# A change to a kernel

A Trainium2 kernel in raw Bass. Each change is traced through the code before it is run; then its result is given, and at the end why.

## The inputs

From the reference program:

~~~python
kernel_name = 'mk_seq_postln_d1_jaxref_r4_fa05a4'
~~~

The reference program's inputs, by name, type and shape:

~~~text
L0_attn_x: float32 [8, 1024, 256]
L0_attn_Wq: float32 [256, 256]
L0_attn_bq: float32 [256]
L0_attn_Wk: float32 [256, 256]
L0_attn_bk: float32 [256]
L0_attn_Wv: float32 [256, 256]
L0_attn_bv: float32 [256]
L0_attn_Wo: float32 [256, 256]
L0_attn_bo: float32 [256]
L0_ffn_router_w0: float32 [256, 32]
L0_ffn_wg0: float32 [32, 256, 128]
L0_ffn_wu0: float32 [32, 256, 128]
L0_ffn_wd0: float32 [32, 128, 256]
L0_ffn_router_w1: float32 [256, 32]
L0_ffn_wg1: float32 [32, 256, 128]
L0_ffn_wu1: float32 [32, 256, 128]
L0_ffn_wd1: float32 [32, 128, 256]
~~~

## The kernel

This version passes the check below. Parts that the changes do not touch are left out, as marked.

~~~python
import numpy as np
import concourse.bass as bass
from concourse import mybir
from contextlib import ExitStack
F32, BF16, I32, U32 = mybir.dt.float32, mybir.dt.bfloat16, mybir.dt.int32, mybir.dt.uint32
F32R = mybir.dt.float32r
ALU, ACT, AX = mybir.AluOpType, mybir.ActivationFunctionType, mybir.AxisListType
P = 128
L, D, H, DH = 1024, 256, 16, 16
DC = D // P
G = 4
HALF = 512
KC = L // P
UPB = H // G
STEPS = (L // HALF) * KC
SPB = UPB * STEPS
LEAD = STEPS + 10
NPART, NTERM = 2, 3
Q_RUNS, K_RUNS = ((0, 0, 1), (1, 0, 2)), ((0, 0, 2), (2, 0, 1))
ROWS = NTERM * DH
# ... lines 21 to 24 left out
NSTK = 3
NBR, NAR, NPR = 3, 2, 3
# ... lines 27 to 30 left out
NE, HID, NG, TOPK = 32, 128, 2, 2
RSQRT_SEED = 0x5F3759DF
def n_tiles(tokens):
    return (tokens * TOPK + NE * (P - 1)) // P
def const_layout(tiles):
    at, out = 0, {}
    for name, width in (("ident", P), ("tri", P), ("iota", max(tiles, P)),
                        ("scan", NG * NE * KC), ("pid", 1)):
        out[name] = (at, width)
        at += width
    return out, at
def schedule(nb):
    b_jobs, a_jobs = {}, {}
    put = lambda jobs, t, *job: jobs.setdefault(t, []).append(job)
    for b in range(nb):
# ... lines 46 to 52 stand in the diff
        for i in range(KC):
# ... lines 54 to 62 stand in the diff
QUARTER = L // QUARTERS
# ... lines 64 to 79 stand in the diff
    for t in range(first, steps_end):
        if 0 <= t < n_steps:
            for j in HEADS:
                b_no[("S", t, j)] = nb_all
                nb_all += 1
        for job in b_jobs.get(t, []):
            b_no[job] = nb_all
            nb_all += 1
        if 0 <= t + LEAD < n_steps:
            a_no[("A", t + LEAD)] = na_all
            na_all += 2
        for job in a_jobs.get(t, []):
            a_no[job] = na_all
            na_all += 1
    with ExitStack() as ctx:
        sb = lambda name, shape, dt=F32: ctx.enter_context(nc.sbuf_tensor(name + "_sb", shape, dt))
        ps = lambda name, shape: ctx.enter_context(nc.psum_tensor(name, shape, F32))
        sem = lambda name: ctx.enter_context(nc.semaphore(name))
        x_t = sb("x_t", [P, DC, L])
# ... lines 99 to 101 left out
        trig = sb("trig", [P, 2, L])
        router = sb("router", [P, DC, NG * NE])
        feat_qk = sb("feat_qk", [P, 2, L])
        feat = [feat_qk[:, i, :] for i in range(2)]
        swapped = sb("swapped", [P, L])
        parts = [sb(f"parts_{n}", [P, NPART, L]) for n in "qk"]
        x1_t = parts[0][:, :, :].rearrange("p n l -> p (n l)").rearrange("p (t c q) -> p t c q", c=DC, q=P)
        q_stack = [sb(f"q_stack{i}", [P, PAIRS_U, L]) for i in range(NSTK)]
        k_stack = [sb(f"k_stack{i}", [P, PAIRS_U, L]) for i in range(NSTK)]
# ... lines 111 to 116 left out
        o_feat = [sb(f"o_feat{i}", [P, DC, L]) for i in range(2)]
        o_den = sb("o_den", [P, DC, L])
        listed = keep["listed"]
        den = sb("den", [P, H * L // P])
# ... lines 121 to 123 left out
        logits = sb("logits", [P, KC * NG, NE])
# ... lines 125 to 129 left out
        hot = [sb(f"hot{i}", [P, NG, KC, NE], BF16) for i in range(TOPK)]
        totals, incl = (sb(n, [P, NG * NE * KC]) for n in ("totals", "incl"))
        rank_of = logits[:, :, :].rearrange("p a e -> p (a e)")
# ... lines 133 to 138 left out
        s_bfill, s_bdrain = sem("b_filled"), sem("b_drained")
        s_afill, s_adrain = sem("a_filled"), sem("a_drained")
        s_pv, s_ocp = sem("pv_done"), sem("o_copied")
        s_den = sem("den_moved")
        s_oraw = sem("o_raw_out")
        s_swap, s_parts = sem("swapped_in"), sem("parts_out")
        s_pool, s_mask = sem("pool_step"), sem("upper_parts_made")
        s_stack = [sem(f"stack_in{i}") for i in range(NSTK)]
        s_mrow = sem("max_rows_in")
        s_max, s_recip, s_norm = sem("max_parts_made"), sem("reciprocals_made"), sem("norm_step")
        s_scaled = sem("rows_scaled")
        s_top, s_route, s_rank = sem("top2_step"), sem("route_step"), sem("rank_step")
        s_x1 = sem("x1_out")
        s_eexp = sem("router_exp")
        s_blank, s_cleared = sem("blank_out"), sem("list_cleared")
        s_list = keep["s_list"]
        block = ctx.enter_context(nc.Block())
# ... lines 156 to 172 stand in the diff
            pool_no[(name, args)] = count
            count += {"split": SPLIT_STEPS, "bias_y": 1, "norm_o": 2 * DC, "choose": 0, "rank_sums": 0, "list": 0}[name]
        norm_o_done = lambda b: pool_no[("norm_o", (b,))] + 2 * DC
        split_done = lambda n: pool_no[("split", divmod(n, DC))] + SPLIT_STEPS
        def rotate(eng, b, c, which):
            at = pool_no[("split", (b, c))] + 3 * which
            n = b * DC + c
            f = feat[which]
            eng.wait_ge(s_bdrain, b_no[("QK"[which], b, c, QUARTERS - 1)] + 1)
            eng.wait_ge(s_swap, 16 * 2 * (2 * n + which + 1))
            eng.tensor_tensor(f[:, :], f[:, :], trig[:, 0, :], ALU.mult).then_inc(s_pool, 1)
            eng.tensor_tensor(swapped[:, :], swapped[:, :], trig[:, 1, :], ALU.mult).then_inc(s_pool, 1)
            eng.wait_ge(s_pool, at + 2)
            eng.tensor_tensor(f[:, :], f[:, :], swapped[:, :], ALU.add).then_inc(s_pool, 1)
        def lower(eng, b, c, which):
            n = b * DC + c
            eng.wait_ge(s_mask, 2 * n + which + 1)
            if n:
                eng.wait_ge(s_parts, 16 * 2 * n)
            eng.tensor_tensor(parts[which][:, 1, :], feat[which][:, :], parts[which][:, 0, :],
                              ALU.subtract).then_inc(s_pool, 1)
        def upper(vec, b, c, which):
# ... lines 195 to 201 stand in the diff
                              ALU.bitwise_and).then_inc(s_mask, 1)
        def norm_o(eng, b):
            at = pool_no[("norm_o", (b,))]
            eng.wait_ge(s_oraw, 16 * (G + 1) * UPB * (b + 1))
            eng.wait_ge(s_den, 16 * (2 + H) * (b + 1))
            for c in range(DC):
                o = o_feat[b % 2][:, c, :]
                eng.tensor_tensor(o, o, o_den[:, c, :], ALU.mult).then_inc(s_pool, 1)
                eng.wait_ge(s_pool, at + 2 * c + 1)
                eng.tensor_scalar(o, o, bias[:, 2, c:c + 1], None, ALU.add).then_inc(s_pool, 1)
        def choose(pool, b):
            n = KC * NG
# ... lines 214 to 217 left out
            pool.tensor_scalar(keep["weight"][:, 0, :, tile], by(denom[:, :]), 0.5, None, ALU.mult).then_inc(s_route, 1)
            for kk in range(TOPK):
                pool.tensor_copy(keep["expert"][:, kk, :, tile], by(top_idx[:, :, kk])).then_inc(s_route, 1)
            pool.wait_ge(s_route, at + 5)
            pool.tensor_tensor(keep["weight"][:, 1, :, tile], by(exps[:, n * NE:]),
                               keep["weight"][:, 0, :, tile], ALU.mult).then_inc(s_route, 1)
        def rank_sums(pool, b):
# ... lines 225 to 231 left out
            pool.tensor_tensor(get(totals[:, :]), get(totals[:, :]),
                              keep["count"][:, :, :].unsqueeze(3).to_broadcast([P, NG, NE, KC]), ALU.add).then_inc(s_rank, 1)
            pool.wait_ge(s_rank, at + 4)
            pool.tensor_tensor(keep["count"][:, :, :], keep["count"][:, :, :],
# ... lines 236 to 243 left out
        def _(sp):
            sp.dma_start(x_t[:, :, :], dram["x_t"][0]).then_inc(s_xt, 16)
            for dst, src in ((w_q, "w_q"), (bias, "bias"), (w_k, "w_k"), (consts, "consts"), (trig, "trig"), (w_v, "w_v"),
                             (w_o, "w_o"), (bo_row, "bo_row"), (router, "router")):
                sp.dma_start(dst[:], dram[src][:]).then_inc(s_par, 16)
            def swap(b, c, which):
                sp.wait_ge(s_bdrain, b_no[("QK"[which], b, c, QUARTERS - 1)] + 1)
# ... lines 251 to 256 left out
            def parts_out(b, c, which):
# ... lines 258 to 261 left out
            def stack(u):
# ... lines 263 to 265 left out
                if u >= NSTK:
                    sp.wait_ge(s_bfill, b_no[("S", STEPS * (u - NSTK + 1) - 1, HEADS[-1])] + 1)
                sp.wait_ge(s_ones, 2 * NSTK)
                for stk, which, runs in ((q_stack, 0, Q_RUNS), (k_stack, 1, K_RUNS)):
                    src = dram["parts"][b * DC + c, which].rearrange("t (r j) l -> (t r) j l", j=2 * G)
                    for side in range(2):
                        head = (g % 2) * G + side
                        for term, part, n in runs:
                            lo = side * SIDE + term * DH
                            sp.dma_start(stk[u % NSTK][lo:lo + n * DH, :, :],
                                         src[part * DH:(part + n) * DH, head:head + G - 1:2, :]
                                         ).then_inc(s_stack[u % NSTK], 16)
            def max_row(u):
                sp.wait_ge(s_bdrain, b_no[("M", u)] + 1)
# ... lines 280 to 286 left out
            def o_out(u):
                b, g = divmod(u, UPB)
                sp.wait_ge(s_ocp, 2 * (u + 1))
                if g == 0 and b >= 2:
                    sp.wait_ge(s_afill, a_no[("O", b - 2, KC - 1)] + 1)
# ... lines 292 to 303 left out
            def den_out(b):
# ... lines 305 to 309 left out
                for h in range(H):
                    lo = h % (P // DH) * DH
                    sp.dma_start(o_den[lo:lo + DH, h * DH // P, :],
                                 dram["inv"][b, h:h + 1, :].to_broadcast([DH, L])).then_inc(s_den, 16)
            def blank(i):
                tiles = dram["rows"].rearrange("(t p) w -> p t w", p=P)[:, i * BLANK:min((i + 1) * BLANK, n_tiles(nb * L)), :]
                if i == 0:
                    sp.wait_ge(s_ones, 2 * NSTK + 4)
                    sp.dma_start(dram["list"].rearrange("(p a w) o -> p a (w o)", p=P, w=D),
                                 keep["blank"][:, 0:D].bitcast(I32).unsqueeze(1).to_broadcast([P, NE * nb * L // (P * D), D])
                                 ).then_inc(s_cleared, 16)
                sp.dma_start(tiles, keep["blank"][:, :].unsqueeze(1).to_broadcast([P, tiles.shape[1], D + 2])
                             ).then_inc(s_blank, 16)
            def next_x(b):
                sp.wait_ge(s_bfill, max(b_no[("K", b - 1, 1, QUARTERS - 1)], b_no[("V", b - 1, KC - 1)]) + 1)
                sp.dma_start(x_t[:, :, :], dram["x_t"][b]).then_inc(s_xt, 16)
            def residual(b):
                if b:
                    sp.wait_ge(s_x1, 16 * b)
                    sp.wait_ge(s_bfill, b_no[("T", b - 1, KC // 2 - 1)] + 1)
                sp.dma_start(y[:, :, :], dram["x"][b]).then_inc(s_y, 16)
            def x1_out(b):
                sp.wait_ge(s_scaled, KC * (b + 1))
                sp.dma_start(dram["x1"][b * L:(b + 1) * L, :].rearrange("(t p) d -> p t d", p=P),
                             y[:, :, :]).then_inc(s_x1, 16)
            turns = []
            for i in range(n_blank):
                turns.append(((i + 1) * (n_steps - 8) / (n_blank + 1) + 0.5, 9, blank, (i,)))
            for b in range(nb):
                for c in range(DC):
# ... lines 340 to 354 stand in the diff
                turns.append((STEPS * u - 6, 2, max_row, (u,)))
                turns.append((STEPS * (u + 1) + 2, 3, o_out, (u,)))
            turns.sort(key=lambda x: (x[0], x[1]))
            for _, _, transfer, args in turns:
                transfer(*args)
            sp.wait_ge(s_x1, 16 * nb)
            sp.wait_ge(s_blank, 16 * n_blank)
            sp.wait_ge(s_cleared, 16)
        @block.gpsimd
        def _(pool):
            for i in range(NSTK):
                for n, lo in enumerate((SIDE // 2, SIDE + SIDE // 2)):
# ... lines 367 to 374 left out
            pool.memset(keep["blank"][:, :], 0.0).then_inc(s_ones, 1)
            pool.wait_ge(s_ones, 2 * NSTK + 4)
            pool.wait_ge(s_par, 16 * 9)
            for _, name, args in pool_order:
# ... lines 379 to 385 left out
                elif name == "bias_y":
                    b, = args
                    pool.wait_ge(s_y, 16 * (b + 1))
                    pool.tensor_tensor(y[:, :, :], y[:, :, :], bo_row[:, :].unsqueeze(1).to_broadcast([P, KC, D]),
                                       ALU.add).then_inc(s_pool, 1)
                elif name == "norm_o" and args != (nb - 1,):
                    norm_o(pool, *args)
                elif name == "choose":
                    choose(pool, *args)
                elif name == "rank_sums":
                    rank_sums(pool, *args)
                elif name == "list":
# ... lines 398 to 404 stand in the diff
            def arrived():
                filled[0] += 1
                act.wait_ge(s_bfill, filled[0])
                return ps_b[(filled[0] - 1) % NBR]
            def features(which, b, c, q):
                src = arrived()
                if (b, c) == (0, 0):
                    act.wait_ge(s_par, 16 * 9)
                elif q == 0:
                    act.wait_ge(s_pool, split_done(b * DC + c - 1))
                act.activation(feat[which][:, q * QUARTER:(q + 1) * QUARTER], src[:, 0:QUARTER], ACT.Identity,
                               bias=bias[:, which, c:c + 1]).then_inc(s_bdrain, 1)
            def values(b, i):
                src = arrived()
                if b >= 2:
                    act.wait_ge(s_pv, SPB * (b - 1))
                act.activation(v_sb[b % 2][:, i * H * VW:(i + 1) * H * VW].rearrange("p (h d) -> p h d", d=VW)[:, :, 0:DH],
                               src[:, 0:D].rearrange("p (h d) -> p h d", d=DH), ACT.Copy).then_inc(s_bdrain, 1)
            def columns(b, i):
# ... lines 424 to 430 stand in the diff
                src = arrived()
                if u:
                    act.wait_ge(s_mrow, 16 * 2 * NPART * u)
                act.activation(max_rows[:, :], src[0:G * KC * NPART, 0:P], ACT.Copy).then_inc(s_bdrain, 1)
            for t in range(first, steps_end):
                if 0 <= t < n_steps:
                    for j in HEADS:
                        src = arrived()
                        if t >= NPR:
                            act.wait_ge(s_pv, t - NPR + 1)
                        act.activation(probs[t % NPR][:, j, :], src[:, :], ACT.Exp,
                                       scale=float(DH) ** -0.5).then_inc(s_bdrain, 1)
                n = t - PV_LAG
                if 0 <= n < n_steps and n % KC == KC - 1:
                    done = n // KC
                    act.wait_ge(s_pv, n + 1)
                    if done >= 2 and done % 2 == 0:
                        act.wait_ge(s_oraw, 16 * (G + 1) * (done // 2))
                    act.activation(o_raw[:, done % 2, :], ps_o[:, :], ACT.Copy).then_inc(s_ocp, 1)
                for name, *args in b_jobs.get(t, []):
                    if name in ("Q", "K"):
                        features("QK".index(name), *args)
                    elif name == "V":
                        values(*args)
                    elif name == "T":
                        columns(*args)
# ... lines 457 to 469 stand in the diff
        def _(pe):
            b_next, a_next = [0], [0]
            def b_tile():
                n = b_next[0]
                b_next[0] += 1
                if n >= NBR:
                    pe.wait_ge(s_bdrain, n - NBR + 1)
                return ps_b[n % NBR]
            def a_tile():
                n = a_next[0]
                a_next[0] += 1
                if n >= NAR:
                    pe.wait_ge(s_adrain, n - NAR + 1)
                return ps_a[n % NAR]
            def features(which, b, c, q):
# ... lines 485 to 489 left out
                for dc in range(DC):
                    ins = pe.matmul(out[:, 0:QUARTER], w[:, dc, c * P:(c + 1) * P], x_t[:, dc, q * QUARTER:(q + 1) * QUARTER],
                                    start=dc == 0, stop=dc == DC - 1)
                ins.then_inc(s_bfill, 1)
            def values(b, i):
                out = b_tile()
                for dc in range(DC):
                    ins = pe.matmul(out[:, 0:D], x_t[:, dc, i * P:(i + 1) * P], w_v[:, dc, :],
                                    start=dc == 0, stop=dc == DC - 1)
                ins.then_inc(s_bfill, 1)
            def columns(b, i):
                out = b_tile()
                pe.wait_ge(s_scaled, KC * (b + 1))
                for a in range(2):
                    for dc in range(DC):
                        at = (a * DC + dc) * P
                        ins = pe.transpose(out[:, at:at + P], y[:, 2 * i + a, dc * P:(dc + 1) * P], con("ident"))
                ins.then_inc(s_bfill, 1)
            def maxima_rows(u):
                out = b_tile()
                pe.wait_ge(s_max, MAX_STEPS * (u + 1))
                pe.transpose(out[0:G * KC * NPART, 0:P], max_parts[:, :, :, :].rearrange("p s i n -> p (s i n)"),
                             con("ident")).then_inc(s_bfill, 1)
            def project_out(b, i):
                out = a_tile()
                pe.wait_ge(s_pool, norm_o_done(b))
                for c in range(DC):
# ... lines 517 to 528 stand in the diff
                out = a_tile()
                pe.wait_ge(s_route, ROUTE_STEPS * (b + 1))
                for half, lhs in enumerate((ones_bf, tri_bf)):
                    for kk in range(TOPK):
                        ins = pe.matmul(out[:, half, :], lhs[:, :], hot[kk][:, :, :, :].rearrange("p g t e -> p (g t e)"),
                                        start=kk == 0, stop=kk == TOPK - 1)
                ins.then_inc(s_afill, 1)
            def score_t(t, j):
                u, s = divmod(t, STEPS)
                qh, kc = divmod(s, KC)
                lo, jj = j % 2 * SIDE, j // 2
                out = b_tile()
# ... lines 541 to 545 left out
            def score(ta, side, kh, out):
                u, i = divmod(ta, STEPS)
# ... lines 548 to 551 left out
                ins = pe.matmul(out[:, kh, :], q_stack[u % NSTK][lo:lo + ROWS, jj, qt * P:(qt + 1) * P].bitcast(F32R),
                                k_stack[u % NSTK][lo:lo + ROWS, jj, kh * HALF:(kh + 1) * HALF].bitcast(F32R),
                                start=True, stop=True)
                if kh == 1:
                    ins.then_inc(s_afill, 1)
            def pv(t):
                u, s = divmod(t, STEPS)
                b, g = divmod(u, UPB)
                kc = s % KC
                pe.wait_ge(s_bdrain, b_no[("S", t, HEADS[-1])] + 1)
                if t % SPB == 0:
                    pe.wait_ge(s_bdrain, b_no[("V", b, KC - 1)] + 1)
# ... lines 564 to 566 left out
                for j in range(G):
                    at = (kc * H + g * G + j) * VW
                    ins = pe.matmul(ps_o[32 * j:32 * j + 32, :], v[:, at:at + 32], probs[t % NPR][:, j, :],
                                    start=kc == 0, stop=kc == KC - 1)
                ins.then_inc(s_pv, 1)
            pe.wait_ge(s_ones, 2 * NSTK + 3)
            pe.wait_ge(s_set, 2)
            for t in range(first, steps_end):
                ta = t + LEAD
                in_a, in_b = 0 <= ta < n_steps, 0 <= t < n_steps
                for k in range(2):
# ... lines 578 to 583 left out
                    if k == 0 and 0 <= t - PV_LAG < n_steps:
                        pv(t - PV_LAG)
                for name, *args in b_jobs.get(t, []):
# ... lines 587 to 590 left out
                    elif name == "T":
# ... lines 592 to 594 left out
                for name, *args in a_jobs.get(t, []):
                    if name == "O":
                        project_out(*args)
                    elif name == "L":
                        route(*args)
                    else:
                        count(*args)
        @block.vector
        def _(vec):
            filled = [0]
            def arrived():
                filled[0] += 1
                vec.wait_ge(s_afill, filled[0])
                return ps_a[(filled[0] - 1) % NAR]
            def add_heads(b, i):
# ... lines 610 to 618 stand in the diff
                                src[:, 0, :].rearrange("p (g t e) -> p g t e", g=NG, t=KC)).then_inc(s_rank, 1)
                vec.tensor_copy(rank_of[:, :], src[:, 1, :]).then_inc(s_adrain, 1)
            def split_max(u):
                vec.wait_ge(s_adrain, a_no[("A", STEPS * (u + 1) - 1)] + 2)
                if u:
                    vec.wait_ge(s_bfill, b_no[("M", u - 1)] + 1)
                vec.tensor_scalar(max_parts[:, :, 0, :].bitcast(I32), maxima[u % 2][:, :, :].bitcast(I32), TOP12, None,
                                  ALU.bitwise_and).then_inc(s_max, 1)
                vec.wait_ge(s_max, MAX_STEPS * u + 1)
                vec.tensor_tensor(max_parts[:, :, 1, :], maxima[u % 2][:, :, :], max_parts[:, :, 0, :],
                                  ALU.subtract).then_inc(s_max, 1)
                yield 2
            def split_upper(b, c, which):
                upper(vec, b, c, which)
                yield 0
            def recip(b):
                vec.wait_ge(s_den, 16 * ((2 + H) * b + 1))
                vec.reciprocal(den[:, :], den[:, :]).then_inc(s_recip, 1)
                yield 6
            def norm(b):
                at = NORM_STEPS * b
                vec.wait_ge(s_adrain, a_no[("O", b, KC - 1)] + 1)
                for i in range(KC):
                    vec.bn_stats(stats[:, i, :], y[:, i, :]).then_inc(s_norm, 1)
                    yield 3
                vec.wait_ge(s_norm, at + KC)
                for i in range(KC):
                    vec.bn_aggr(mean_var[:, i, :], stats[:, i, :]).then_inc(s_norm, 1)
                    yield 1
                vec.wait_ge(s_norm, at + 2 * KC)
                yield from inverse_root(vec, s_norm, at + 2 * KC, mean_var[:, :, 1], rstd, half_var, newton)
                vec.wait_ge(s_norm, at + 2 * KC + 12)
                vec.scalar_tensor_tensor(shift[:, :], mean_var[:, :, 0], -1.0, rstd[:, :], ALU.mult, ALU.mult).then_inc(s_norm, 1)
                yield 1
# ... lines 653 to 659 stand in the diff
                vec.wait_ge(s_top, at + n)
                vec.tensor_tensor(shifted[:, 0:n * NE].rearrange("p (a e) -> p a e", e=NE), logits[:, :, :],
                                  top_val[:, :, 0:1].to_broadcast([P, n, NE]), ALU.subtract).then_inc(s_top, 1)
                yield 6
                vec.tensor_tensor(shifted[:, n * NE:], top_val[:, :, 1], top_val[:, :, 0], ALU.subtract).then_inc(s_top, 1)
                yield 1
                for i in range(n):
                    vec.max_index(top_idx[:, i, :], top_val[:, i, :], logits[:, i, :]).then_inc(s_top, 1)
                    yield 1
            def route(b):
                n = KC * NG
                at = ROUTE_STEPS * b
                vec.wait_ge(s_eexp, b + 1)
                vec.tensor_reduce(denom[:, :], exps[:, 0:n * NE].rearrange("p (a e) -> p a e", e=NE), AX.X, ALU.add).then_inc(s_route, 1)
                yield 6
                vec.wait_ge(s_route, at + 1)
                vec.reciprocal(denom[:, :], denom[:, :]).then_inc(s_route, 1)
                yield 1
            def marks(b):
                tile = slice(b * KC, (b + 1) * KC)
                vec.wait_ge(s_route, ROUTE_STEPS * b + 6)
                for kk in range(TOPK):
                    vec.tensor_tensor(hot[kk][:, :, :, :],
                                      con("iota")[:, 0:NE].unsqueeze(1).unsqueeze(1).to_broadcast([P, NG, KC, NE]),
                                      keep["expert"][:, kk, :, tile].unsqueeze(3).to_broadcast([P, NG, KC, NE]),
                                      ALU.is_equal).then_inc(s_route, 1)
                    yield 6
            def ranks(b):
                at = RANK_STEPS * b
                vec.wait_ge(s_rank, at + 1)
                vec.wait_ge(s_adrain, a_no[("R", b)] + 1)
                vec.tensor_tensor_scan(incl[:, :], con("scan"), totals[:, :], 0.0, ALU.mult, ALU.add).then_inc(s_rank, 1)
                yield 6
            def ranks_of_choices(b):
                at = RANK_STEPS * b
                tile = slice(b * KC, (b + 1) * KC)
                rr = rank_of[:, :].rearrange("p (g t e) -> p g t e", g=NG, t=KC)
                ii = incl[:, :].rearrange("p (g t e) -> p g t e", g=NG, t=KC)
                vec.wait_ge(s_rank, at + 8)
                vec.tensor_reduce(keep["rank"][:, 0, :, tile], ii, AX.X, ALU.add).then_inc(s_rank, 1)
                yield 6
                vec.tensor_reduce(keep["rank"][:, 1, :, tile], rr, AX.X, ALU.add).then_inc(s_rank, 1)
                yield 6
                vec.wait_ge(s_rank, at + 10)
                if b:
                    vec.wait_ge(s_list, 16 * TOPK * KC * b)
                vec.scalar_tensor_tensor(listed[:, :, :], keep["expert"][:, :, 0, tile], float(nb * L),
                                         keep["rank"][:, :, 0, tile], ALU.mult, ALU.add).then_inc(s_rank, 1)
                yield 1
            chores = [(STEPS * u - 10, 0, split_max(u)) for u in range(n_units)]
# ... lines 710 to 719 stand in the diff
                    ready = [x for x in chores if x[0] <= t and (room > 0 or x[1] == 0)]
                    if not ready:
                        break
                    chore = min(ready, key=lambda x: (x[1] != 0, x[0]))
                    cost = next(chore[2], None)
                    if cost is None:
                        chores.remove(chore)
                    else:
                        room -= cost
            vec.wait_ge(s_par, 16 * 9)
            vec.memset(keep["count"][:, :, :], 0.0).then_inc(s_set, 1)
            vec.tensor_scalar(keep["token"][:, :], con("iota")[:, 0:nb * KC], float(P), con("pid"), ALU.mult,
# ... lines 732 to 739 left out
            for t in range(first, steps_end):
                if t == n_steps + 7:
# ... lines 742 to 744 left out
                if 0 <= ta < n_steps:
                    u, i = divmod(ta, STEPS)
                    if i == 0 and u >= 2:
                        vec.wait_ge(s_max, MAX_STEPS * (u - 1))
                    for k in range(2):
                        src = arrived()
                        vec.tensor_reduce(maxima[u % 2][:, 1 - k, i:i + 1], src[:, :, :].rearrange("p a q -> p (a q)"), AX.X,
                                          ALU.max).then_inc(s_adrain, 1)
                between(t)
                for name, *args in a_jobs.get(t, []):
                    if name == "O":
                        add_heads(*args)
                    elif name == "L":
                        take_logits(*args)
                    else:
                        take_counts(*args)
            for _, _, chore in sorted(chores, key=lambda x: x[0]):
# ... lines 762 to 782 left out
def tables(tiles):
    cols, width = const_layout(tiles)
    out = np.zeros((P, width), np.float32)
    trig = np.zeros((P, 2, L), np.float32)
    put = lambda name, v: out.__setitem__((slice(None), slice(cols[name][0], cols[name][0] + cols[name][1])), v)
    inv_freq = (np.float32(1.0) / np.float32(10000.0) ** (np.arange(0, DH, 2, dtype=np.float32) / np.float32(DH))).astype(np.float32)
    angle = (np.arange(L, dtype=np.float32)[:, None] * inv_freq[None, :]).astype(np.float32).T
# ... lines 790 to 792 left out
    put("ident", np.eye(P, dtype=np.float32))
    put("tri", np.triu(np.ones((P, P), np.float32), 1))
    put("iota", np.arange(cols["iota"][1], dtype=np.float32)[None, :])
    put("scan", (np.arange(NG * NE * KC) % KC != 0).astype(np.float32)[None, :])
    put("pid", np.arange(P, dtype=np.float32)[:, None])
    return out, trig
def host_arrays(inp, nb):
# ... lines 800 to 802 left out
    out = {
        "x_t": np.ascontiguousarray(x.transpose(0, 2, 1).reshape(nb, DC, P, L).transpose(0, 2, 1, 3)),
        "x": np.ascontiguousarray(x.reshape(nb, KC, P, D).transpose(0, 2, 1, 3)),
        "w_q": chunks(inp["attn_Wq"].T[:, by_dim]),
        "w_k": chunks(inp["attn_Wk"].T[:, by_dim]),
        "w_v": chunks(inp["attn_Wv"].T),
        "w_o": chunks(inp["attn_Wo"].T),
        "bias": np.ascontiguousarray(np.stack([inp["attn_bq"][by_dim], inp["attn_bk"][by_dim], inp["attn_bv"]])
                                     .reshape(3, DC, P).transpose(2, 0, 1)),
        "bo_row": np.ascontiguousarray(np.broadcast_to(inp["attn_bo"][None, :], (P, D))),
        "router": chunks(np.concatenate([inp["ffn_router_w0"], inp["ffn_router_w1"]], axis=1)),
    }
    out["consts"], out["trig"] = tables(n_tiles(nb * L))
    by_chunk = lambda w: w.reshape(NE, DC, P, HID).transpose(2, 0, 1, 3)
    for g in range(NG):
        out[f"w_gu{g}"] = np.ascontiguousarray(np.stack([by_chunk(inp[f"ffn_wg{g}"]), by_chunk(inp[f"ffn_wu{g}"])], axis=3))
        out[f"w_d{g}"] = np.ascontiguousarray(inp[f"ffn_wd{g}"].transpose(1, 0, 2))
    return out
def expert_phase(nc, nb, dram, keep, cols):
    tokens = nb * L
# ... lines 823 to 825 left out
    NXG, NXT, NY, NXS, NID = 6, 3, 4, 4, 11
    NC = TOPK * NXS
    ACC_STEP = 10
    CHORE = 4
    PAIRS = TOPK * TT
# ... lines 831 to 840 left out
    with ExitStack() as ctx:
        sb = lambda name, shape, dt=F32: ctx.enter_context(nc.sbuf_tensor(name + "_sb", shape, dt))
        ps = lambda name, shape: ctx.enter_context(nc.psum_tensor(name, shape, F32))
        sem = lambda name: ctx.enter_context(nc.semaphore(name))
        consts = keep["consts"]
# ... lines 846 to 850 left out
        spread = [sb(f"spread{i}", [P, TOPK, D + 2]) for i in range(NXS)]
        meta = sb("meta", [P, TT, TOPK, 2])
# ... lines 853 to 859 left out
        back = [spread[i // TOPK][:, i % TOPK, 0:D] for i in range(NC)]
        NB = min(TT, NE * DC * 2 * HID // (TOPK * D))
        last = w_gu[1][:, 0:NB * TOPK * D].rearrange("p (n k d) -> p n k d", n=NB, k=TOPK)
# ... lines 863 to 871 left out
        pos_f = sb("pos_f", [P, TOPK, TT])
        pos = sb("pos", [P, TOPK, NG, TT], I32)
# ... lines 874 to 904 left out
        s_scales, s_fin, s_out = sem("scales_ready"), sem("normalised"), keep["s_out"]
# ... lines 906 to 921 left out
        def spread_out(eng, t):
            if t >= 0:
                eng.wait_ge(s_list[t % NXS], 16 * TOPK * (t // NXS + 1))
        def load_ids(sp, n):
            if n == 0:
                sp.wait_ge(s_owner, 1)
                sp.wait_ge(keep["s_list"], 16 * TOPK * KC * nb)
# ... lines 929 to 932 left out
            sp.dma_start(ids[:, n:n + 1], dram["list"][bass.ds(at, P), :]).then_inc(s_ids[n % NID], 16)
        def load_spread(sp, t):
            spread_out(sp, t - NXS)
            sp.dma_start(spread[t % NXS][:, :, 0:D],
                         dram["x1"][t * P:(t + 1) * P, :].unsqueeze(1).to_broadcast([P, TOPK, D])).then_inc(s_xs[t % NXS], 16)
# ... lines 938 to 945 left out
        def load_last(sp, t):
            if t >= NB:
                sp.wait_ge(s_add, PAIRS + t - NB + 1)
            lo = NT * P + t * P * TOPK
            sp.dma_start(last[:, t % NB, :, :],
                         dram["y"][1][lo:lo + P * TOPK, :].rearrange("(p k) d -> p k d", k=TOPK)).then_inc(s_last[t % NB], 16)
# ... lines 952 to 959 left out
        adds = [(0, t, kk) for t in range(TT) for kk in range(TOPK)]
        @block.sync
        def _(sp):
# ... lines 963 to 969 left out
            for n in range(N):
# ... lines 971 to 988 left out
                for b in range(nb):
                    if n == NT + 2 + ACC_STEP * b:
                        if b == 0:
                            sp.wait_ge(s_gu, NT)
                        sp.dma_start(acc[:, b * KC:(b + 1) * KC, :],
                                     dram["x1"][b * L:(b + 1) * L, :].rearrange("(t p) d -> p t d", p=P)).then_inc(s_acc[b], 16)
# ... lines 995 to 998 left out
        def _(pool):
# ... lines 1000 to 1005 left out
            def spread_rows(t):
                pool.wait_ge(s_xs[t % NXS], 16 * (t // NXS + 1))
                pool.wait_ge(s_meta, t + 1)
                for kk in range(TOPK):
                    pool.indirect_dma_start(dram["rows"], bass.IndirectOffsetOnAxis(ap=pos[:, kk, 1, t:t + 1], axis=0),
                                            spread[t % NXS][:, kk, :], None).then_inc(s_list[t % NXS], 16)
# ... lines 1012 to 1015 left out
            def fetch(a):
                g, t, kk = adds[a]
# ... lines 1018 to 1023 left out
                pool.indirect_dma_start(back[a % NC], None, dram["y"][g],
                                        bass.IndirectOffsetOnAxis(ap=pos[:, kk, g, t:t + 1], axis=0)).then_inc(s_back[a % NC], 16)
            list_tokens(pool, nb - 1, dram, keep)
# ... lines 1027 to 1066 left out
        def _(pe):
# ... lines 1068 to 1070 left out
            def transpose_x(n):
# ... lines 1072 to 1077 left out
                for dc in range(DC):
                    ins = pe.transpose(ps_x[n % 2][:, dc, :], x_rows[n % NXG][:, dc * P:(dc + 1) * P], con("ident"))
                ins.then_inc(s_xt, 1)
            def gate_up(n, e):
# ... lines 1082 to 1087 left out
                for dc in range(DC):
                    ins = pe.matmul(ps_g[n % 2][:, 0:2 * HID], x_cols[n % NXT][:, dc, :],
                                    w_gu[g][:, bass.ds(e * (DC * 2 * HID) + dc * 2 * HID, 2 * HID)],
                                    start=dc == 0, stop=dc == DC - 1)
                ins.then_inc(s_gu, 1)
# ... lines 1093 to 1125 left out
        def _(vec):
            done = [0]
            def step(ins, chained=True):
                ins.then_inc(s_route, 1)
# ... lines 1130 to 1132 left out
            def positions(g):
                n = TT // POS_CUTS
                for kk in range(TOPK):
                    for i in range(POS_CUTS):
                        tiles = slice(i * n, (i + 1) * n)
                        step(vec.tensor_tensor(full[:, :, :], con("iota")[:, 0:NE].unsqueeze(1).to_broadcast([P, n, NE]),
                                               keep["expert"][:, kk, g, tiles].unsqueeze(2).to_broadcast([P, n, NE]), ALU.is_equal))
# ... lines 1140 to 1143 left out
                        step(vec.tensor_reduce(pos_f[:, kk, tiles], full[:, :, :], AX.X, ALU.add))
                        yield
                step(vec.tensor_tensor(pos_f[:, :, :], pos_f[:, :, :], keep["rank"][:, :, g, :], ALU.add))
# ... lines 1147 to 1149 left out
            def metas():
                place_t = meta[:, :, :, 0]
                step(vec.tensor_scalar(tile_id[:, 0:1], con("pid"), float(TOPK), float(NT * P), ALU.mult, ALU.add))
                for kk in range(TOPK):
                    step(vec.tensor_scalar(place_t[:, :, kk], con("iota")[:, 0:TT], float(TOPK * P), tile_id[:, 0:1],
                                           ALU.mult, ALU.add), chained=kk == TOPK - 1)
                step(vec.tensor_scalar(place_t[:, :, 1], place_t[:, :, 1], 1.0, None, ALU.add))
                step(vec.tensor_copy(meta[:, :, :, 1], keep["weight"][:, :, 1, :].rearrange("p k t -> p t k")))
# ... lines 1158 to 1162 left out
            step(vec.tensor_scalar(n_int[:, :, :], keep["count"][:, :, :], float(P - 1), None, ALU.add))
            step(vec.tensor_scalar(n_int[:, :, :], n_int[:, :, :], 7, None, ALU.arith_shift_right))
            step(vec.tensor_copy(n_fl[:, :, :], n_int[:, :, :]))
            for g in range(NG):
                ins = vec.tensor_tensor_scan(ends[:, g, :], ones_ne[:, g, :], n_fl[:, g, :], 0.0, ALU.mult, ALU.add)
                step(ins, chained=g == NG - 1)
# ... lines 1169 to 1191 left out
            chores = positions(0)
# ... lines 1193 to 1216 left out
            def add(a):
                g, t, kk = adds[a]
# ... lines 1219 to 1222 left out
                vec.scalar_tensor_tensor(acc[:, t, :], back[a % NC], keep["weight"][:, kk, g, t:t + 1], acc[:, t, :],
                                         ALU.mult, ALU.add).then_inc(s_add, 1)
            for n in range(N + 2):
                tile_work(n)
                if CHORE <= n < NT:
                    next(chores, None)
# ... lines 1229 to 1268 left out
def build(nc, nb, a):
    tokens = nb * L
    cols, width = const_layout(n_tiles(tokens))
    with ExitStack() as ctx:
        sb = lambda name, shape, dt=F32: ctx.enter_context(nc.sbuf_tensor(name + "_sb", shape, dt))
        keep = {
            "rank": sb("rank", [P, TOPK, NG, nb * KC]),
            "expert": sb("expert", [P, TOPK, NG, nb * KC]),
            "weight": sb("weight", [P, TOPK, NG, nb * KC]),
# ... lines 1278 to 1281 left out
            "listed": sb("listed", [P, TOPK, KC], I32),
# ... lines 1283 to 1285 left out
        dram = dict(a)
        dram["parts"] = nc.dram_tensor("parts_dram", [nb * DC, 2, NPART, P, L], F32, kind="Internal").ap()
        dram["den"] = nc.dram_tensor("den_dram", [nb, H, L], F32, kind="Internal").ap()
        dram["inv"] = nc.dram_tensor("inv_dram", [nb, H, L], F32, kind="Internal").ap()
        listed = n_tiles(tokens) * P
        dram["list"] = nc.dram_tensor("list_dram", [NE * tokens, 1], I32, kind="Internal").ap()
        dram["rows"] = nc.dram_tensor("rows_dram", [listed, D + 2], F32, kind="Internal").ap()
        dram["y"] = [nc.dram_tensor(f"y_dram{g}", [listed + g * tokens * TOPK, D], F32, kind="Internal").ap()
                     for g in range(NG)]
        dram["x1"] = nc.dram_tensor("x1_dram", [tokens, D], F32, kind="Internal").ap()
        attention_phase(nc, nb, dram, keep, cols)
        expert_phase(nc, nb, dram, keep, cols)
def kernel(**inputs):
# ... lines 1299 to 1305 left out
    args["out"] = nc.dram_tensor("out", (nb, L, D), F32, kind="ExternalOutput").ap()
    build(nc, nb, args)
    return run_bass_kernel_spmd(nc, [arrays], core_ids=[0]).results[0]["out"]
~~~

## The check

Each version is built for the chip and then run in the instruction-level simulator with its race detector on. The run must end, and the outputs must be finite and agree with the reference within bounds. A version can fail by a data race, a semaphore race, a deadlock, NaN or inf, wrong values, a read of memory that it has not written, or a refusal by the build. The simulator fills memory that was never written with NaN and refuses most reads of bytes that still belong to an earlier tile. The race detector takes semaphore waits and drains, with what follows from them, as order. Queue order serves between TensorE's matmuls and transposes, except in the row-tile case below; on another engine it does not order a compute instruction's write after an earlier compute instruction's read, whatever the distance. It also counts as data races, when nothing orders them, two engines on one PSUM bank and 32-partition quadrant, reads included; two matmuls from different row tiles of one tiling mode into one bank and quadrant; and two Pool instructions in which different Q7 cores both read or both write the same 16 partitions, the cores being counted from each operand's start partition. A wait on an engine's compute instruction covers its earlier compute instructions. Most reads of SBUF or PSUM bytes last written under another tensor's name are refused, padding included.

## Change 1, to the kernel above

~~~diff
--- before.py
+++ after.py
@@ -46,7 +46,7 @@
         start, end = SPB * b, SPB * (b + 1)
         for u in range(UPB):
             put(b_jobs, start + STEPS * u - 7, "M", UPB * b + u)
-        for c, at in enumerate((start - 50, start - 20)):
+        for c, at in enumerate((start - 56, start - 24)):
             for q in range(QUARTERS):
                 put(b_jobs, at + q, "Q", b, c, q)
                 put(b_jobs, at + QUARTERS + q, "K", b, c, q)
@@ -54,9 +54,9 @@
             put(b_jobs, start - 7 + i, "V", b, i)
             put(a_jobs, end + 22 + i, "O", b, i)
         for i in range(KC // 2):
-            put(b_jobs, end + 46 + i, "T", b, i)
-        put(a_jobs, end + 51, "L", b)
-        put(a_jobs, end + 72, "R", b)
+            put(b_jobs, end + 48 + i, "T", b, i)
+            put(a_jobs, end + 50 + i, "L", b, i)
+        put(a_jobs, end + 76, "R", b)
     return b_jobs, a_jobs
 BLANK = 4
 QUARTERS = 4
@@ -64,16 +64,17 @@
 HEADS = (0, 2, 1, 3)
 MAX_STEPS, NORM_STEPS, TOP_STEPS, ROUTE_STEPS, RANK_STEPS = 2, 2 * KC + 13, 2 * KC * NG + 2, 8, 11
 SPLIT_STEPS = 8
-def list_tokens(pool, b, dram, keep):
+def list_tokens(pool, b, dram, keep, pace=lambda n: None):
     for t in range(KC):
         for kk in range(TOPK):
+            pace(t * TOPK + kk)
             pool.indirect_dma_start(dram["list"], bass.IndirectOffsetOnAxis(ap=keep["listed"][:, kk, t:t + 1], axis=0),
                                     keep["token"][:, b * KC + t:b * KC + t + 1], None).then_inc(keep["s_list"], 16)
 def attention_phase(nc, nb, dram, keep, cols):
     b_jobs, a_jobs = schedule(nb)
     n_steps = SPB * nb
     first = min(b_jobs)
-    steps_end = n_steps + 82
+    steps_end = n_steps + 86
     n_units = UPB * nb
     n_blank = -(-n_tiles(nb * L) // BLANK)
     b_no, a_no, nb_all, na_all = {}, {}, 0, 0
@@ -156,17 +157,17 @@
         consts = keep["consts"]
         con = lambda name: consts[:, cols[name][0]:cols[name][0] + cols[name][1]]
         pool_no = {}
-        k_step = lambda b, c: SPB * b + (-42, -12)[c]
+        k_step = lambda b, c: SPB * b + (-48, -16)[c]
         pool_order = []
         for b in range(nb):
             for c in range(DC):
                 pool_order.append((k_step(b, c), "split", (b, c)))
-            pool_order.append((SPB * b + 54, "bias_y", (b,)))
+            pool_order.append((SPB * b + 57, "bias_y", (b,)))
             pool_order.append((SPB * (b + 1) + 8, "norm_o", (b,)))
-            pool_order.append((SPB * (b + 1) + 66, "choose", (b,)))
-            pool_order.append((SPB * (b + 1) + 74, "rank_sums", (b,)))
+            pool_order.append((SPB * (b + 1) + 69, "choose", (b,)))
+            pool_order.append((SPB * (b + 1) + 78, "rank_sums", (b,)))
             if b < nb - 1:
-                pool_order.append((SPB * (b + 2) + 32, "list", (b,)))
+                pool_order.append((SPB * (b + 2) + 27, "list", (b,)))
         pool_order.sort(key=lambda x: x[0])
         count = 0
         for _, name, args in pool_order:
@@ -195,7 +196,7 @@
             n = b * DC + c
             vec.wait_ge(s_pool, pool_no[("split", (b, c))] + 3 * (which + 1))
             if which == 0 and c == 1 and b >= 2:
-                vec.wait_ge(s_afill, a_no[("L", b - 2)] + 1)
+                vec.wait_ge(s_afill, a_no[("L", b - 2, KC // 2 - 1)] + 1)
             if n:
                 vec.wait_ge(s_parts, 16 * 2 * n)
             vec.tensor_scalar(parts[which][:, 0, :].bitcast(I32), feat[which][:, :].bitcast(I32), TOP12, None,
@@ -340,15 +341,15 @@
                     t = k_step(b, c)
                     turns.append((t + 1, 0, swap, (b, c, 0)))
                     turns.append((t + 3, 0, swap, (b, c, 1)))
-                    turns.append((t + 9, 0, parts_out, (b, c, 0)))
-                    turns.append((t + 10, 0, parts_out, (b, c, 1)))
+                    turns.append((t + 13, 0, parts_out, (b, c, 0)))
+                    turns.append((t + 14, 0, parts_out, (b, c, 1)))
                     for g in (2 * c, 2 * c + 1):
                         u = UPB * b + g
-                        turns.append((max(t + 11, STEPS * (u - 2) + 1), 1, stack, (u,)))
-                turns.append((SPB * b + 52, 4, residual, (b,)))
+                        turns.append((max(t + 15, STEPS * (u - 2) + 1), 1, stack, (u,)))
+                turns.append((SPB * b + 54, 4, residual, (b,)))
                 turns.append((SPB * (b + 1) + 3, 4, den_in, (b,)))
                 turns.append((SPB * (b + 1) + 6, 4, den_out, (b,)))
-                turns.append((SPB * (b + 1) + 47, 5, x1_out, (b,)))
+                turns.append((SPB * (b + 1) + 48, 5, x1_out, (b,)))
                 if b + 1 < nb:
                     turns.append((SPB * b + 3, 6, next_x, (b + 1,)))
             for u in range(n_units):
@@ -398,7 +399,9 @@
                     b, = args
                     pool.wait_ge(s_rank, RANK_STEPS * (b + 1))
                     pool.wait_ge(s_cleared, 16)
-                    list_tokens(pool, b, dram, keep)
+                    after = SPB * (b + 2) + 26
+                    list_tokens(pool, b, dram, keep,
+                                lambda n: pool.wait_ge(s_pv, min(after + n, n_steps)))
         @block.scalar
         def _(act):
             filled = [0]
@@ -424,7 +427,7 @@
                 src = arrived()
                 act.wait_ge(s_parts, 16 * 2 * min((b + 2) * DC + 1, nb * DC))
                 if i == 0 and b == nb - 1:
-                    act.wait_ge(s_afill, a_no[("L", b - 1)] + 1)
+                    act.wait_ge(s_afill, a_no[("L", b - 1, KC // 2 - 1)] + 1)
                 act.activation(x1_t[:, 2 * i:2 * i + 2, :, :], src[:, :].rearrange("p (a b c) -> p a b c", a=2, b=DC),
                                ACT.Copy).then_inc(s_bdrain, 1)
             def maxima_rows(u):
@@ -457,13 +460,13 @@
                     else:
                         maxima_rows(*args)
                 for b in range(nb):
-                    i = t - SPB * (b + 1) - 42
+                    i = t - SPB * (b + 1) - 43
                     if 0 <= i < KC // 2:
                         act.wait_ge(s_norm, NORM_STEPS * (b + 1))
                         for a in (2 * i, 2 * i + 1):
                             act.activation(y[:, a, :], y[:, a, :], ACT.Identity, bias=shift[:, a:a + 1],
                                            scale=rstd[:, a:a + 1]).then_inc(s_scaled, 1)
-                    if t == SPB * (b + 1) + 63:
+                    if t == SPB * (b + 1) + 67:
                         act.wait_ge(s_top, TOP_STEPS * (b + 1))
                         act.activation(exps[:, :], shifted[:, :], ACT.Exp).then_inc(s_eexp, 1)
         @block.tensor
@@ -517,12 +520,12 @@
                     ins = pe.matmul(out[:, 0, 0:D], o_feat[b % 2][:, c, i * P:(i + 1) * P], w_o[:, c, :],
                                     start=c == 0, stop=c == DC - 1)
                 ins.then_inc(s_afill, 1)
-            def route(b):
+            def route(b, i):
                 out = a_tile()
-                pe.wait_ge(s_bdrain, b_no[("T", b, KC // 2 - 1)] + 1)
-                for i in range(KC):
+                pe.wait_ge(s_bdrain, b_no[("T", b, i)] + 1)
+                for a in range(2):
                     for dc in range(DC):
-                        ins = pe.matmul(out[:, 0, i * NG * NE:(i + 1) * NG * NE], x1_t[:, i, dc, :], router[:, dc, :],
+                        ins = pe.matmul(out[:, 0, a * NG * NE:(a + 1) * NG * NE], x1_t[:, 2 * i + a, dc, :], router[:, dc, :],
                                         start=dc == 0, stop=dc == DC - 1)
                 ins.then_inc(s_afill, 1)
             def count(b):
@@ -610,9 +613,11 @@
                 src = arrived()
                 vec.wait_ge(s_pool, pool_no[("bias_y", (b,))] + 1)
                 vec.tensor_tensor(y[:, i, :], src[:, 0, 0:D], y[:, i, :], ALU.add).then_inc(s_adrain, 1)
-            def take_logits(b):
+            def take_logits(b, i):
                 src = arrived()
-                vec.tensor_copy(logits[:, :, :], src[:, 0, :].rearrange("p (a e) -> p a e", e=NE)).then_inc(s_adrain, 1)
+                n = 2 * NG * NE
+                vec.tensor_copy(logits[:, 2 * NG * i:2 * NG * (i + 1), :],
+                                src[:, 0, 0:n].rearrange("p (a e) -> p a e", e=NE)).then_inc(s_adrain, 1)
             def take_counts(b):
                 src = arrived()
                 vec.tensor_copy(totals[:, :].rearrange("p (g e t) -> p g t e", g=NG, t=KC),
@@ -653,7 +658,7 @@
             def top2(b):
                 n = KC * NG
                 at = TOP_STEPS * b
-                vec.wait_ge(s_adrain, a_no[("L", b)] + 1)
+                vec.wait_ge(s_adrain, a_no[("L", b, KC // 2 - 1)] + 1)
                 for i in range(n):
                     vec.max(top_val[:, i, :], logits[:, i, :]).then_inc(s_top, 1)
                     yield 1
@@ -710,10 +715,10 @@
             for b in range(nb):
                 for c in range(DC):
                     if b or c:
-                        chores += [(k_step(b, c) + 5, 0, split_upper(b, c, 0)), (k_step(b, c) + 8, 0, split_upper(b, c, 1))]
+                        chores += [(k_step(b, c) + 8, 0, split_upper(b, c, 0)), (k_step(b, c) + 11, 0, split_upper(b, c, 1))]
                 end = SPB * (b + 1)
-                chores += [(end + 5, 1, recip(b)), (end + 30, 2, norm(b)), (end + 52, 3, top2(b)), (end + 64, 4, route(b)),
-                           (end + 69, 4, marks(b)), (end + 73, 5, ranks(b)), (end + 80, 6, ranks_of_choices(b))]
+                chores += [(end + 5, 1, recip(b)), (end + 30, 2, norm(b)), (end + 55, 3, top2(b)), (end + 68, 4, route(b)),
+                           (end + 72, 4, marks(b)), (end + 77, 5, ranks(b)), (end + 84, 6, ranks_of_choices(b))]
             def between(t):
                 room = 4 if 0 <= t + LEAD < n_steps else 1 << 30
                 while True:
~~~

### Trace

1. The hunks, in order.
- `schedule`: Q/K at start-56 and start-24, T at end+48+i, L split into four jobs ("L", b, i) at end+50+i, R at end+76.
- `list_tokens` gains `pace`; `steps_end` is n_steps+86.
- `k_step` becomes -48/-16, and the Pool times move.
- `upper` waits on `a_no[("L", b - 2, KC // 2 - 1)]`.
- SP turns: parts_out +13/+14, stack +15, residual 54, x1_out 48.
- Pool's list adds waits on `s_pv`.
- `columns` waits on the new L key.
- ACT scaling moves to 43..46 and exp to 67.
- PE `route(b, i)` does two tiles into `ps_a`; `take_logits(b, i)` copies 128 columns.
- `top2` takes the new key, and the chore times move.

2. Constants: KC=8, STEPS=16, UPB=4, SPB=64, LEAD=26. Times below are taken modulo 64, relative to a batch start.

3. Numbering. `a_no[job]` is keyed by the tuple in `a_jobs`, so ("L", b, 0..3) each take one number. PE calls `route(*args)`, VectorE calls `take_logits(*args)`, and both walk the same list. No O (22..29), L (50..53) or R (76) shares a step. The printed readers of the old key (`upper`, `columns`, `top2`) are all changed.

4. PSUM and shapes. `out[:, 0, a*64:(a+1)*64]`, a=0,1, gives columns 0..127. Each dc pair closes before the next starts, so a start that clears the bank's bits hits no open group; the Trainium skill's PSUM page makes only interleaved groups harmful. The copy reads `src[:, 0, 0:n]` with n=128: exactly the written bytes. The destination `logits[:, 4i:4i+4, :]` matches 2 tiles × NG × NE, and i=3 ends at row 16.

5. Does L(b,i) read x1_t too early? It waits for `b_no[("T", b, i)] + 1`, and T(b,i) wrote tiles 2i and 2i+1, the tiles read. T(b,i+1) writes other tiles. PE issues T at 48+i and L at 50+i, so ACT can reach that drain first.

6. x1_t lies over `parts[0]`. T(b) waits on `s_parts` for split (b+2, 0), whose parts_out turns are at 29 and 30, before 48. The next write there is `upper(b+2, 1, 0)` at 48+8=56. It waits for the last L(b), issued by PE at 53, and VectorE consumed L(b,3) at its own step 53. T(b) over the reads of L(b-1): for b<nb-1 the `s_parts` wait covers split (b+1,1), whose `upper` waited for L(b-1,3). For b=nb-1 the explicit wait in `columns` stands. Ordered.

7. `rank_of` is `logits`. `take_logits(b+1, 0)` writes after `ranks_of_choices(b)` has read, both on VectorE, where queue order does not suffice. Between them `norm(b+1)` waits on `s_norm` for VectorE instructions issued later than those reads (chore at 20, done by 22; norm at 30; L at 50), and such a wait covers earlier ones. `take_counts(b)` after `max_index`: VectorE's `route` waited on `s_eexp`, and ACT's exp waited for all 34 `s_top` steps. Closed.

8. Chore budget, room 4 per step, `split_max` and `split_upper` first whatever the room, then oldest first, overrun allowed. `route` at 4 costs 6, then 1 at step 5, followed by `recip` 6. `split_max` is at 6, `marks` at 8 and 9, `ranks` at 13, `ranks_of_choices` at 20..22. `norm` starts at 30: eight bn_stats in four steps, eight bn_aggr in two, then `inverse_root` with yields not shown. ACT now waits at 43 rather than 42, and no other costed chore is queued ahead at step 30, so slack grows. `top2`: 55..58 for 16 max, 59 for the subtraction, about 60..64 for the rest; exp waits at 67. All fit.

9. Order on Pool per period: choose 5, norm_o 8, rank_sums 14, split c0 16, list 27, split c1 48, bias_y 57. Before, it was 2, 8, 10, 22, 32, 52, 54: the same sequence. Choose at 5 needs VectorE's reciprocal at step 5, and `marks` at 8 needs choose. `rank_sums` needs `ranks` (13). `ranks_of_choices` at 20 needs `rank_sums`. The split's `upper` chores at 24 and 27 need Pool's rotates, which need SP swaps (17, 19) after K's drain (Q/K c0 at 8..15). No arrow turns back.

10. Can the new `s_pv` waits hang? For b, after = SPB(b+2)+26, so n=0, 7, 15 wait for 26, 33, 41. Pool is released about when PE runs step 41 plus PV_LAG. PV_LAG is left out, but `probs[t % NPR]` with ACT's wait for t-NPR+1 confines it to 3 or less. PE up to step 44 needs K(c1) at 44..47 at most, and `features` there needs split c0, done before list. VectorE first needs Pool again at 56. For b=nb-2 the value is min(…, n_steps), which PE reaches. In the expert phase the default `pace` does nothing. `s_pv` is only incremented by PE, so no other increment can meet the wait.

11. `listed` reuse: `ranks_of_choices(b)` at 20 waits `16 * TOPK * KC * b`. List(b-1) ended its pacing near SPB(b+2)-23, well before.

12. SP order. `next_x` at 3 follows `den_in` at 3 and `o_out` at 2, which wait on ACT's copy at -1+PV_LAG, no later than 2. Q of the next batch at 8 needs the x load: SP waits on nothing beyond step 2 or 3, so the shift from 14 to 8 stays live. x1_out at 48 needs ACT's scaling at 46, and swap at 49 follows it without a cycle. Residual at 54 needs x1_out and T(b-1,3) at 51, and both waits are printed.

13. Stacks: c0 units are loaded at turn max(31, 33)=33; PE's first A for that unit is at 38. For batch 0 it is -33 against -26; c1 at -1 against +6. feat reuse: Q(c1) at -24 waits for `split_done`, whose chores sit at -40 and -37.

14. The tail: room is unlimited from n_steps-26. L ends at 53 with top2 at 55, exp 67, route 68, choose 69, marks 72, R 76, ranks 77, rank_sums 78, ranks_of_choices 84, all below 86. ACT's T for the last batch waits only for L(nb-2,3), long past.

15. Weighing: no fault found on printed lines. Aliases among the left-out allocations cannot be checked. The riskiest new access is the VectorE write of x1_t's bytes after four separate route groups, closed by `a_no[("L", b - 2, KC // 2 - 1)] + 1`; the riskiest wait is Pool's `s_pv` pacing, closed by `min(after + n, n_steps)`. A pass is forecast.

Verdict before the run: it passes the check (chance of passing: 88 in 100).

### Result

The version passed the check. It also gave the right result on a Trainium2 chip.

## Why change 1 passed

A near version deadlocked:

~~~text
DeadlockException: Deadlock detected!
simulate(): machine quiescent with 13 timeline(s) still parked — deadlock:
  Core 0: DVE waits for PL, PL waits for PE, PE waits for DVE.
  Core 0: DVE is stuck at I-21879 (EventSemaphore, just before kernel.py:202): pool_step (Sem117) is 66 and must be >= 69. PL I-1511 (TensorTensor, kernel.py:184) would add 1, but comes 3 instructions after I-1507, where PL is stuck; 101 more instructions would add to it.
[cut]
~~~

From that version to this one:

~~~diff
--- before.py
+++ after.py
@@ -400,7 +400,7 @@
                     pool.wait_ge(s_rank, RANK_STEPS * (b + 1))
                     pool.wait_ge(s_cleared, 16)
-                    after = SPB * (b + 2) + 28
+                    after = SPB * (b + 2) + 26
                     list_tokens(pool, b, dram, keep,
-                                lambda n: pool.wait_ge(s_pv, min(after + 2 * n, n_steps)))
+                                lambda n: pool.wait_ge(s_pv, min(after + n, n_steps)))
         @block.scalar
         def _(act):
~~~

The easiest place to break is Pool's new pacing: `list` now holds Pool's in-order queue until `s_pv` reaches a schedule step, and `split` c1 sits behind it. Here the last wait of `list` 0 is 128+26+15 = 169, while VectorE first needs `split` (3, 1) in `split_upper(3, 1, 0)`, a chore at k_step 176 + 8 = 184. PE gets to 169 without that chore, so `min(after + n, n_steps)` keeps the loop open.

In the near version the last wait is 128+28+30 = 186, later than 184. By the code's order Pool's count is 66 when `split` (3, 1) starts, and `upper` asks for 66+3 = 69: the message's numbers. VectorE sits in that wait and drains no `ps_a` tile. PE can fill only `NAR` = 2 more and stops in step 186, short of the pv that makes `s_pv` 186 (likely n = 15; `PV_LAG` is not printed). Pool waits for PE, PE for VectorE, VectorE for Pool, as the message says. The rule comes from the code's in-order queues and waits, confirmed by the message.

The trace in hindsight. The forecast was right. Step 10 decided it: last wait at 41 in the period, VectorE's next need of Pool at 56; the near version's last value there is 58.
False or loose words:
- Step 10, "PE runs step 41 plus PV_LAG", is one step late, though its "about" allows it: `s_pv` 41 needs pv(40), issued in step 40 plus `PV_LAG`.
- Step 13, "For batch 0 it is -33": max(-33, -31) = -31 for unit 0, against -26. "c1 at -1": max(-1, 1) = 1 for unit 2, against 6. "c0 units are loaded at turn max(31, 33)=33" holds only for the batch's first unit; the second's turn is 49, against its first A at 54. All still precede.
- Step 14, "waits only for L(nb-2,3)": `columns` also waits on `s_parts`.

Steps 8 and 10 rested partly on left-out lines, `inverse_root` and `PV_LAG`. The pass settles those doubts and step 15's about aliases for the simulator; the chip run gave the right result.

To carry over. When an in-order queue's work is paced by another engine's progress counter, compute the last paced value and check that it falls before the first step at which any engine that progress depends on needs work queued behind the paced block.
